# A change to a kernel

A Trainium2 kernel in raw Bass. Each change is traced through the code before it is run; then its result is given, and at the end why.

## The inputs

From the reference program:

~~~python
kernel_name = 'mk_lm_tower_d1_tok_ids4096_r4_9bf0c8'
~~~

The reference program's inputs, by name, type and shape:

~~~text
x: int32 [4, 512]
L0_tok_A: float32 [16, 50257]
L0_tok_B: float32 [1024, 16]
L0_attn_Wqk_w: float32 [256, 1024]
L0_attn_Wqk_b: float32 [256]
L0_attn_Wv_w: float32 [128, 1024]
L0_attn_Wv_b: float32 [128]
L0_attn_Wo_w: float32 [1024, 128]
L0_attn_Wo_b: float32 [1024]
L0_ffn_gate_q: int32 [3584, 1024]
L0_ffn_gate_s: float32 [3584, 8]
L0_ffn_up_q: int32 [3584, 1024]
L0_ffn_up_s: float32 [3584, 8]
L0_ffn_down_q: int32 [1024, 3584]
L0_ffn_down_s: float32 [1024, 28]
~~~

## The kernel

This version passes the check below. Parts that the changes do not touch are left out, as marked.

~~~python
from contextlib import ExitStack
import concourse.bass as bass
from concourse import mybir
ALU = mybir.AluOpType
ACT = mybir.ActivationFunctionType
AX = mybir.AxisListType
F32 = mybir.dt.float32
F16 = mybir.dt.float16
BF16 = mybir.dt.bfloat16
I32 = mybir.dt.int32
P = 128
def lm_tower_kernel(nc, ids, A_T, B_T, wqkv_T, qkv_b, wo_T, wo_b, gu_q, gu_s, dn_q, dn_s, out):
    NT = ids.shape[1]
    R, D = B_T.shape
    HD = wo_T.shape[0]
    H = 8
    E = HD // H
    KD = D // P
    NB = 4
    TB = NT // NB
    S = TB * P
# ... lines 22 to 24 left out
    EPS = 1e-5
    TERMS = 6
    KS = TERMS * E
    KX = KS + 3
    KM = KS + 2
    HG = 4
    VC = 32
    XS = 1024.0
    ctx = ExitStack()
    with ctx:
        def sb(name, shape, dt):
            return ctx.enter_context(nc.sbuf_tensor(name, shape, dt))
        def sem(name):
            return ctx.enter_context(nc.semaphore(name))
        hres = sb("hres", [P, NT, D], F32)
        xT = sb("xT", [P, NB, KD, 2, S], F16)
        wreg = sb("wreg", [P, 8 * D], F32)
        flat = wreg[:, :]
# ... lines 43 to 47 left out
        sums = sb("sums", [P, 11 * S], F32)
# ... lines 49 to 54 left out
        identf = sb("identf", [P, P], F32)
        identb = sb("identb", [P, P], BF16)
        ids_sb = sb("ids_sb", [P, NT], I32)
        low = sb("low", [P, NT, R], F32)
        lowx = sb("lowx", [P, NT, R], F32)
        lres = sums[:, 0:NT * R].rearrange("p (n r) -> p n r", n=NT)
        yl = sums[:, NT * R:2 * NT * R].rearrange("p (n r) -> p n r", n=NT)
        lpart = sums[:, 2 * NT * R:3 * NT * R].bitcast(BF16).rearrange("p (j n r) -> p j n r", j=2, n=NT)
        st1 = sb("st1", [P, TB, 2, 6], F32)
        mv1 = sb("mv1", [P, TB, 2], F32)
        rs1 = sb("rs1", [P, NT], F32)
# ... lines 66 to 68 left out
        mhalf = sb("mhalf", [P, NT], F32)
        nmax = sb("nmax", [P, 2, TB], F32)
        nparts = sb("nparts", [P, 2, 2, TB], BF16)
        rden = sb("rden", [P, TB, HG], F32)
# ... lines 73 to 78 stand in the diff
        wqkv = flat[:, 0:KD * 3 * HD].rearrange("p (k n) -> p k n", k=KD)
# ... lines 80 to 92 stand in the diff
        woT = zflat[:, 0:D]
        lowTs0 = zflat[:, D:2 * D].bitcast(BF16)
        lstack = hres[:, NT - 2, 0:NT * KX // 2].bitcast(BF16).rearrange("p (n c) -> p n c", n=NT)
        vend = 2 * D
        vx = hres[:, NT - 6:NT - 2, :].rearrange("p a c -> p (a c)")\
# ... lines 98 to 102 left out
        rtmp = sums[:, tend:tend + 2 * IT * KD].rearrange("p (n k) -> p n k", k=KD)
        rfloor = sums[:, tend + 2 * IT * KD:tend + 2 * IT * (KD + 1)]
        xs = sums[:, 0:2 * D].rearrange("p (n c) -> p n c", n=2)
        vheads = vx.rearrange("p t b h c -> p t (b h) c")
# ... lines 107 to 124 stand in the diff
            return sums[:, 5 * D:5 * D + S] if n % 2 else tz[:, 0, :]
        def htile(t):
# ... lines 127 to 132 left out
        def bank(i, n=1):
            return banks[:, i, :] if n == 1 else banks[:, i:i + n, :]
        def bankb(i):
            return banks[:, i, :].bitcast(BF16)
        ids_in = sem("ids_in")
        BT_in = sem("BT_in")
        bias_in = sem("bias_in")
        wqkv_in = sem("wqkv_in")
# ... lines 141 to 147 stand in the diff
        sall_made = sem("sall_made")
        spow_step = sem("spow_step")
        Bc_step = sem("Bc_step")
        BcT_ps = sem("BcT_ps")
        boparts_made = sem("boparts_made")
        Bc_made = sem("Bc_made")
        M_ps = sem("M_ps")
        chain = sem("chain")
        Bs_in = sem("Bs_in")
        Ms_in = sem("Ms_in")
        lstack_made = sem("lstack_made")
        lstackT_ps = sem("lstackT_ps")
        lowTs_made = sem("lowTs_made")
        y_ps = sem("y_ps")
        dve_step = sem("dve_step")
        waited = sem("waited")
        var1_made = sem("var1_made")
        rstd1_made = sem("rstd1_made")
        var2_made = sem("var2_made")
        rstd2_made = sem("rstd2_made")
        qkv_ps = sem("qkv_ps")
        part1_made = sem("part1_made")
        res1_made = sem("res1_made")
# ... lines 171 to 180 stand in the diff
        maxrow_ps = sem("maxrow_ps")
        maxrow_made = sem("maxrow_made")
# ... lines 183 to 224 left out
        def tiles(eng, slot, head, lag):
            turns = (NT - head) // TB
            for s in range(head):
                slot(s, s, 0)
            with eng.Fori(0, turns) as i:
                for r in range(head, head + TB):
                    slot(i * TB + r, r, i)
            for s in range(head + turns * TB, NT + lag):
                slot(s, s, 0)
        def tile_live(r, lag):
            return lag <= r < NT + lag
        NU = NB * H
# ... lines 237 to 276 left out
        def stand(eng):
            eng.sem_inc(waited, 1)
        @block.sync
        def _(sp):
            sp.dma_start(ids_sb[:, :], ids).then_inc(ids_in, 16)
            sp.dma_start(BT, B_T).then_inc(BT_in, 16)
            sp.dma_start(wqkv, wqkv_T.rearrange("(k p) n -> p k n", p=P)).then_inc(wqkv_in, 16)
            sp.dma_start(brow[:, 0, 0:3 * HD], qkv_b).then_inc(bias_in, 16)
            sp.dma_start(hres[:, NT - 1, D // 2:D // 2 + 2 * IT * KD].rearrange("p (b c) -> p b c", b=NBLK),
                         gu_s.rearrange("b p c -> p b c")).then_inc(sall_in, 16)
            sp.dma_start(ds_ld, dn_s).then_inc(sall_in, 16)
            sp.dma_start(bo[:, 0, :], wo_b.partition_broadcast(1)).then_inc(bo_in, 16)
            sp.dma_start(woT, wo_T).then_inc(wo_in, 16)
# ... lines 290 to 303 stand in the diff
                    stand(sp)
                sp.dma_start(qst[:, odd, :], src).then_inc(q_in[odd], 16)
# ... lines 306 to 311 left out
            for t in range(NT):
                sp.wait_ge(h_made, t + 1)
                sp.dma_start(hkeep[t * P:(t + 1) * P, :], hres[:, t, :]).then_inc(hkeep_out, 16)
# ... lines 315 to 324 left out
            for t in range(2 * TB, NT):
                sp.dma_start(htile(t), hkeep[t * P:(t + 1) * P, :]).then_inc(hkeep_in, 16)
            for x in range(2 * NT):
                t, j = tail_tile(x)
                if dve_tile(x):
                    sp.wait_ge(dve_out, dve_tiles(x) + 1)
                else:
                    sp.wait_ge(pool_out, x - dve_tiles(x) + 1)
                sp.dma_start(out[t * P:(t + 1) * P, j * S:(j + 1) * S], htile(t)[:, j * S:(j + 1) * S])\
                    .then_inc(out_done, 16)
            sp.wait_ge(out_done, 32 * NT)
        @block.gpsimd
        def _(pool):
            pool.memset(identf[:, :], 0.0).then_inc(ident_step, 1)
            pool.memset(identb[:, :], 0.0).then_inc(ident_step, 1)
            pool.wait_ge(ident_step, 2)
            for m in (identf, identb):
# ... lines 342 to 369 stand in the diff
                    pool.wait_ge(max_made, u * 2)
                    if u >= 3:
                        pool.wait_ge(maxrow_ps, u - 2)
# ... lines 373 to 378 stand in the diff
                stand(pool)
                pool.tensor_copy(dst, qst[:, odd, :]).then_inc(cast_made, 1)
            def set_scales(i, a):
                stand(pool)
                pool.tensor_copy(cur[:, a, :], tab[:, i, :] if isinstance(i, int) else
                                 tab[:, bass.ds(i, 1), :].rearrange("p a c -> p (a c)")).then_inc(cur_set, 1)
# ... lines 385 to 435 left out
            for n, x in enumerate([x for x in range(2 * NT) if not dve_tile(x)]):
# ... lines 437 to 439 left out
                pool.tensor_tensor(hv, hv, stages(n), ALU.add).then_inc(pool_out, 1)
        @block.scalar
        def _(act):
# ... lines 443 to 471 stand in the diff
                           bank(3)[:, 0:KD * IT].rearrange("p (h t) -> p h t", h=KD), ACT.Copy,
                           scale=spow[:, 7:8].bitcast(F32)).then_inc(dtab_made, 1)
            def head_slot(u):
                if group_out(u):
                    g = (u - OUT_LAG) // HG
                    act.wait_ge(pv_ps, g + 1)
                    if g:
                        act.wait_ge(oq_ps, g)
# ... lines 480 to 485 stand in the diff
                        act.activation(exps(u - 2)[:, k, :], bank(4 + k % 2), ACT.Exp).then_inc(ex_made, 1)
# ... lines 487 to 493 stand in the diff
                if has_cell(r):
                    if r % 2 == 0:
# ... lines 496 to 547 left out
        def _(dve):
            done = [0]
            def link(ins):
                done[0] += 1
                ins.then_inc(chain, 1)
                dve.wait_ge(chain, done[0])
            def fill(stack, parts):
                last = None
                for j, (a, c) in enumerate(((0, 3), (3, 5), (5, 6))):
                    last = dve.tensor_copy(stack[:, :, a:c, :],
                                           parts(j).unsqueeze(2).broadcast_to([P, stack.shape[1], c - a, E]))
                return last
            dve.wait_ge(BT_in, 16)
            dve.tensor_reduce(bmean[:, :], BT, AX.X, ALU.add).then_inc(Bc_step, 1)
            dve.wait_ge(Bc_step, 1)
            dve.tensor_scalar(bmean[:, :], bmean[:, :], 1.0 / D, None, ALU.mult).then_inc(Bc_step, 1)
            dve.wait_ge(Bc_step, 2)
            dve.tensor_scalar(BcT, BT, bmean[:, 0:1], None, ALU.subtract).then_inc(Bc_step, 1)
            link(dve.tensor_scalar(Bparts[:, 0, :], BT, 2.0, None, ALU.mult))
            link(dve.scalar_tensor_tensor(out=Bres, in0=BT, scalar=2.0, in1=Bparts[:, 0, :], op0=ALU.mult,
# ... lines 568 to 575 stand in the diff
            link(dve.tensor_tensor(bparts[:, 2, :], brow[:, 1, :], bparts[:, 1, :], ALU.subtract))
            dve.wait_ge(sall_in, 32)
            dve.memset(smax[:, :], 0.0).then_inc(smax_made, 1)
            dve.wait_ge(smax_made, 1)
            for m in range(2):
# ... lines 581 to 607 stand in the diff
            dve.wait_ge(spow_step, 2)
            dve.tensor_tensor(sexp[:, 6:7], sexp[:, 0:1], sexp[:, 1:2], ALU.add).then_inc(spow_step, 1)
            dve.wait_ge(spow_step, 3)
            dve.tensor_scalar(sexp[:, 7:8], sexp[:, 6:7], -114, 1, ALU.add, ALU.max).then_inc(spow_step, 1)
            dve.tensor_scalar(sexp[:, 5:6], sexp[:, 6:7], -1, 347, ALU.mult, ALU.add).then_inc(spow_step, 1)
            dve.wait_ge(spow_step, 5)
            dve.tensor_scalar(sexp[:, 7:8], sexp[:, 7:8], 254, None, ALU.min).then_inc(spow_step, 1)
            dve.tensor_scalar(sexp[:, 5:6], sexp[:, 5:6], 1, 254, ALU.max, ALU.min).then_inc(spow_step, 1)
# ... lines 616 to 674 stand in the diff
                low_ = rfloor.unsqueeze(2).broadcast_to([P, 2 * IT, KD])
# ... lines 676 to 701 left out
            def head_slot(u):
                if 8 <= u < 18:
                    scale_table(u - 8)
                if group_out(u - 1):
# ... lines 706 to 710 left out
                    dve.reciprocal(rden[:, :, :], oq[:, :, :, E]).then_inc(rden_made, 1)
# ... lines 712 to 715 left out
                for a in range(2):
                    if live(u, 0):
                        if a == 0 and u >= 2:
                            dve.wait_ge(nparts_made, 2 * (u - 1))
# ... lines 720 to 725 stand in the diff
                    if tile_live(r, 3):
                        t, b = (r - 3) % TB, i + (r - 3) // TB
                        dve.wait_ge(xhi_made, s * 2 - 5 + j)
                        xd = xT[:, b, 4 * j:4 * j + 4, :, t * P:(t + 1) * P]
                        dve.tensor_tensor(xd[:, :, 1, :], bank(6 + j)
                                          .rearrange("p (k s) -> p k s", k=4), xd[:, :, 0, :], ALU.subtract)\
                            .then_inc(xlo_made, 1)
# ... lines 733 to 794 left out
            def out_add(x):
                if x == 17:
                    dve.wait_ge(hkeep_in, 16 * NT)
                if dve_tile(x):
# ... lines 799 to 801 left out
                    dve.tensor_tensor(hv, bank(x % 4), hv, ALU.add).then_inc(dve_out, 1)
# ... lines 803 to 806 left out
        def _(pe):
            pe.wait_ge(ident_step, 4)
            pe.wait_ge(Bc_step, 3)
            for k in range(KD):
# ... lines 811 to 864 stand in the diff
                        if u:
# ... lines 866 to 870 left out
                def scores_t(k):
                    if live(u, 2):
                        if k == 0:
                            pe.wait_ge(maxrow_made, u - 1)
                        if u >= 3 or k >= 2:
# ... lines 876 to 881 stand in the diff
                if live(u, PV_LAG):
                    g, k = (u - PV_LAG) // HG, (u - PV_LAG) % HG
# ... lines 884 to 889 stand in the diff
                    if k == TB - 1:
                        x.then_inc(pv_ps, 1)
                if live(u, 1):
# ... lines 893 to 897 left out
                    for t in range(TB):
                        x = pe.matmul(bank(6)[KS:KM, t * P:(t + 1) * P], nparts[:, (u - 1) % 2, :, t],
                                      identb[:, :], start=True, stop=True)
                    x.then_inc(maxrow_ps, 1)
# ... lines 902 to 907 stand in the diff
                    if g:
                        pe.wait_ge(o_made, g)
                    pe.wait_ge(maxrow_made, min(u, NU))
                    for t in range(TB):
                        x = pe.transpose(bank(6)[:, t * P:(t + 1) * P], oraw[:, t * P:(t + 1) * P], identf[:, :])
                    x.then_inc(oq_ps, 1)
            pe.wait_ge(ones_set, 4)
            pe.wait_ge(dtab_made, 1)
            heads(head_slot)
            def norm_slot(s, r, i):
                if tile_live(r, 1):
# ... lines 919 to 929 left out
                if tile_live(r, 0):
                    pe.wait_ge(ocur_made, s + 1)
                    pe.transpose(bank(r % 2)[:, 0:HD], o_cur[:, r % 2, :], identf[:, :]).then_inc(oT_ps, 1)
                if tile_live(r, 3):
                    p = (r - 3) % 2
                    pe.wait_ge(xs_made, s - 2)
                    for j in range(2):
                        if r >= 4:
                            pe.wait_ge(xlo_made, s * 2 - 7 + j)
                        for k in range(4):
                            x = pe.transpose(bank(6 + j)[:, k * P:(k + 1) * P],
                                             xs[:, p, (4 * j + k) * P:(4 * j + k + 1) * P], identf[:, :])
# ... lines 942 to 948 stand in the diff
                t, j = tail_tile(x)
                if x == 0:
                    pe.wait_ge(z_made, 2 * CELLS)
                if x % 8 == 0:
                    pe.wait_ge(down_added, (CELLS - 2) * HALVES + KD * (x // 8 + 1))
# ... lines 954 to 1003 left out
def kernel(x, L0_tok_A, L0_tok_B, L0_attn_Wqk_w, L0_attn_Wqk_b, L0_attn_Wv_w, L0_attn_Wv_b, L0_attn_Wo_w,
# ... lines 1005 to 1011 left out
    D = L0_tok_B.shape[0]
    HD = L0_attn_Wv_w.shape[0]
    wqk = arr(L0_attn_Wqk_w).reshape(HD, 2, D)
    bqk = arr(L0_attn_Wqk_b).reshape(HD, 2)
    wqkv = np.concatenate([wqk[:, 0], wqk[:, 1], arr(L0_attn_Wv_w)], 0).T
# ... lines 1017 to 1045 left out
~~~

## The check

Each version is built for the chip and then run in the instruction-level simulator with its race detector on. The run must end, and the outputs must be finite and agree with the reference within bounds. A version can fail by a data race, a semaphore race, a deadlock, NaN or inf, wrong values, a read of memory that it has not written, or a refusal by the build. The simulator fills memory that was never written with NaN and refuses most reads of bytes that still belong to an earlier tile.

## Change 1, to the kernel above

~~~diff
--- before.py
+++ after.py
@@ -73,6 +73,9 @@
         bmean = sb("bmean", [R, 1], F32)
         Bc = sb("Bc", [P, KD, R], F32)
         smax = sb("smax", [P, 4], F32)
+        smaxT = sb("smaxT", [2, P], F32)
+        M = sb("M", [R, R], F32)
+        ones2 = sb("ones2", [2, S], BF16)
         sall = sb("sall", [P, 4], F32)
         sexp = sb("sexp", [P, 8], I32)
         spow = sb("spow", [P, 8], I32)
@@ -80,13 +83,13 @@
         BT = flat[0:R, 3072:4096]
         BcT = flat[0:R, 4096:5120]
         Bs = hres[:, NT - 1, 0:D // 2].bitcast(BF16)
-        MC = 3 * HD + R
-        Ms = flat[:, 6656:6656 + MC // 2].bitcast(BF16)
-        lowTs = flat[:, 6912:7936].bitcast(BF16)
-        part = flat[:, 0:768].bitcast(BF16).rearrange("p (n j c) -> p n j c", n=2, j=3)
-        res1 = flat[:, 1152:1664].rearrange("p (n c) -> p n c", n=2)
-        stk = flat[:, 1920:1920 + 2 * H * KX].bitcast(BF16).rearrange("p (n x h c) -> p n x h c", n=2, x=2, h=H)
-        qstack, kstack = stk[:, :, 0], stk[:, :, 1]
+        MC = 3 * HD
+        Ms = sums[:, 768:768 + MC // 2].bitcast(BF16)
+        lowTs = sums[:, D:2 * D].bitcast(BF16)
+        lowT = flat[0:R, 5120:5120 + D]
+        rows24 = hres[:, 2:5, :].rearrange("p a c -> p (a c)")
+        part = rows24[:, 0:3 * S].bitcast(BF16).rearrange("p (n j c) -> p n j c", n=2, j=3)
+        res = rows24[:, 3 * S:5 * S].rearrange("p (n c) -> p n c", n=2)
         exa = flat[:, 0:HG * TB * S].rearrange("p (n k s) -> p n k s", n=HG, k=TB)
         exb = hres[:, 0:2 * HG, :].rearrange("p a c -> p (a c)").rearrange("p (n k s) -> p n k s", n=HG, k=TB)
         zflat = zT[:, :, :, :, :].rearrange("p q a b c -> p (q a b c)").bitcast(F32)
@@ -107,18 +110,19 @@
         xflat = xT[:, :, :, :, :].rearrange("p a b c d -> p (a b c d)").bitcast(BF16)
         qT = xflat[:, 0:NB * H * S].rearrange("p (u s) -> p u s", s=S)
         kT = xflat[:, NB * H * S:2 * NB * H * S].rearrange("p (u s) -> p u s", s=S)
-        brow = hres[0:1, NT - 8, 0:2 * MC].rearrange("p (j c) -> p j c", j=2)
+        brow = hres[0:1, NT - 11, 0:2 * MC].rearrange("p (j c) -> p j c", j=2)
         bparts = hres[0:1, NT - 9, :].bitcast(BF16)[:, 0:3 * MC].rearrange("p (j c) -> p j c", j=3)
         bo = hres[0:1, 0:2, :]
-        boparts = hres[0:1, NT - 11:NT - 9, :].rearrange("p a c -> p (a c)").bitcast(BF16)[:, 0:3 * D]\
+        boparts = hres[0:1, NT - 8:NT - 6, :].rearrange("p a c -> p (a c)").bitcast(BF16)[:, 0:3 * D]\
             .rearrange("p (j c) -> p j c", j=3)
         Bres = hres[0:R, NT - 4, :]
         Bparts = hres[0:R, NT - 6:NT - 4, :].rearrange("p a c -> p (a c)").bitcast(BF16)[:, 0:3 * D]\
             .rearrange("p (j c) -> p j c", j=3)
         Mf = hres[0:R, NT - 13, 0:MC]
         Mres = hres[0:R, NT - 13, MC:2 * MC]
-        Mparts = hres[0:R, NT - 7, :].bitcast(BF16)[:, 0:3 * MC].rearrange("p (j c) -> p j c", j=3)
+        Mparts = hres[0:R, NT - 10, :].bitcast(BF16)[:, 0:3 * MC].rearrange("p (j c) -> p j c", j=3)
         ds_ld = hres[0:IT, NT - 14, :]
+        qkd = nc.dram_tensor("qkd", (NB, 2, 3, P, S), BF16, kind="Internal").ap()
         hkeep = nc.dram_tensor("hkeep", (NT * P, D), F32, kind="Internal").ap()
         xwords = xT[:, 0:2].rearrange("p b k j s -> p (b k j s)").bitcast(F32)
         def stages(n):
@@ -141,7 +145,20 @@
         wo_in = sem("wo_in")
         bo_in = sem("bo_in")
         sall_in = sem("sall_in")
-        low_in = sem("low_in")
+        low_in = [sem("low_in0"), sem("low_in1")]
+        lowT_ps = sem("lowT_ps")
+        lowT_made = sem("lowT_made")
+        M_made = sem("M_made")
+        smaxT_ps = sem("smaxT_ps")
+        smaxT_step = sem("smaxT_step")
+        sall_ps = sem("sall_ps")
+        qkv_M_ps = sem("qkv_M_ps")
+        Bsb_in = sem("Bsb_in")
+        ones_in = sem("ones_in")
+        ones2_set = sem("ones2_set")
+        qk_out = [sem("qk_out0"), sem("qk_out1")]
+        qk_in = [sem(f"qk_in{b}") for b in range(NB)]
+        qk_in0b = sem("qk_in0b")
         ident_step = sem("ident_step")
         ones_set = sem("ones_set")
         smax_made = sem("smax_made")
@@ -171,10 +188,6 @@
         part2_made = sem("part2_made")
         part3_made = sem("part3_made")
         v_made = sem("v_made")
-        stacks_made = sem("stacks_made")
-        stackT_ps = sem("stackT_ps")
-        qT_made = sem("qT_made")
-        kT_made = sem("kT_made")
         score_ps = sem("score_ps")
         max_made = sem("max_made")
         nparts_made = sem("nparts_made")
@@ -290,14 +303,42 @@
             sp.wait_ge(chain, 4)
             for g, j in enumerate((0, 1, 2, 0, 1, 0)):
                 sp.dma_start(Bs[g * R:(g + 1) * R, :], Bparts[:, j, :]).then_inc(Bs_in, 16)
-            sp.wait_ge(chain, 14)
-            for g, j in enumerate((0, 1, 2, 0, 1, 0)):
+            sp.wait_ge(ones2_set, 1)
+            sp.dma_start(kT[KS:KM, :, :], ones2[:, :].unsqueeze(1).broadcast_to([2, NU, S])).then_inc(ones_in, 16)
+            sp.wait_ge(chain, 12)
+            for g, j in ((0, 0), (2, 2), (4, 1)):
                 sp.dma_start(Ms[g * R:(g + 1) * R, :], Mparts[:, j, :]).then_inc(Ms_in, 16)
             for j in range(3):
                 sp.dma_start(Ms[KS + j:KS + j + 1, :], bparts[:, j, :]).then_inc(Ms_in, 16)
+            def store_parts(i):
+                sp.wait_ge(part3_made, i + 1)
+                sp.dma_start(qkd[i // 2, i % 2].rearrange("j p s -> p j s"), part[:, i % 2, :, :])\
+                    .then_inc(qk_out[i % 2], 16)
+            def load_stack(i, h0, h1, signal):
+                b, x = i // 2, i % 2
+                sp.wait_ge(qk_out[i % 2], 16 * (b + 1))
+                dst = (qT, kT)[x][:, b * H + h0:b * H + h1, :]
+                for r, j in enumerate(((0, 0, 0, 1, 1, 2), (0, 1, 2, 0, 1, 0))[x]):
+                    sp.dma_start(dst[r * E:(r + 1) * E], qkd[b, x, j].rearrange("(h e) s -> e h s", h=H)[:, h0:h1, :])\
+                        .then_inc(signal, 16)
+            store_parts(0)
+            store_parts(1)
+            for i in range(2):
+                load_stack(i, 0, 4, qk_in[0])
+            for i in range(2):
+                load_stack(i, 4, 8, qk_in0b)
+            store_parts(2)
+            store_parts(3)
+            for i in range(2, 4):
+                load_stack(i, 0, H, qk_in[1])
             sp.wait_ge(boparts_made, 1)
             for j in range(3):
-                sp.dma_start(Bs[KS + j:KS + j + 1, :], boparts[:, j, :]).then_inc(Bs_in, 16)
+                sp.dma_start(Bs[KS + j:KS + j + 1, :], boparts[:, j, :]).then_inc(Bsb_in, 16)
+            for b in range(2, NB):
+                for i in range(2 * b, 2 * b + 2):
+                    store_parts(i)
+                for i in range(2 * b, 2 * b + 2):
+                    load_stack(i, 0, H, qk_in[b])
             def load(n, odd, src):
                 if not isinstance(n, int) or n >= 2:
                     sp.wait_ge(cast_made, n - 1)
@@ -342,28 +383,34 @@
                 pool.affine_select(out=m[:, :], in_=m[:, :], compare_op=ALU.not_equal, fill=1.0, base=0,
                                    pattern=[[-1, P]], channel_multiplier=1).then_inc(ident_step, 1)
             pool.wait_ge(ids_in, 16)
-            for t in range(NT):
-                pool.indirect_dma_start(out=low[:, t, :], out_offset=None, in_=A_T,
-                                        in_offset=bass.IndirectOffsetOnAxis(ap=ids_sb[:, t:t + 1], axis=0))\
-                    .then_inc(low_in, 16)
+            def gather(t0, t1):
+                for t in range(t0, t1):
+                    pool.indirect_dma_start(out=low[:, t, :], out_offset=None, in_=A_T,
+                                            in_offset=bass.IndirectOffsetOnAxis(ap=ids_sb[:, t:t + 1], axis=0))\
+                        .then_inc(low_in[t // 8], 16)
+            def rstd1(f):
+                pool.wait_ge(var1_made, f + 1)
+                v = rs1[:, f * 8:f * 8 + 8]
+                pool.tensor_tensor(v, v, mhalf[:, f * 8:f * 8 + 8], ALU.pow).then_inc(rstd1_made, 1)
+            def low_part(i):
+                pool.wait_ge(part2_made, i + 1)
+                pool.tensor_tensor(part[:, i % 2, 2, :], res[:, i % 2, :], part[:, i % 2, 1, :],
+                                   ALU.subtract).then_inc(part3_made, 1)
+            gather(0, 8)
             pool.memset(mhalf[:, :], -0.5).then_inc(ones_set, 1)
-            pool.wait_ge(smax_made, 2)
-            pool.partition_all_reduce(sall[:, 0:2], smax[:, 0:2], P, bass.bass_isa.ReduceOp.max)\
-                .then_inc(sall_made, 1)
-            pool.wait_ge(ones_set, 2)
-            pool.wait_ge(var1_made, 1)
-            pool.tensor_tensor(rs1[:, :], rs1[:, :], mhalf[:, :], ALU.pow).then_inc(rstd1_made, 1)
-            pool.wait_ge(Bs_in, 16 * (TERMS + 3))
+            pool.wait_ge(ones_set, 1)
+            gather(8, 13)
+            rstd1(0)
+            gather(13, NT)
+            low_part(0)
+            low_part(1)
+            rstd1(1)
+            low_part(2)
+            low_part(3)
+            pool.wait_ge(Bs_in, 16 * TERMS)
             vc = vx.rearrange("p t b h c -> p (t b h) c")
             pool.memset(vc[:, :, E:E + 1], 1.0).then_inc(ones_set, 1)
             pool.memset(vc[:, :, E + 1:VC], 0.0).then_inc(ones_set, 1)
-            def qkv_slot(s, r, i):
-                if tile_live(r, 1):
-                    p = (r - 1) % 2
-                    pool.wait_ge(part2_made, s)
-                    pool.tensor_tensor(part[:, p, 2, :], res1[:, p, :], part[:, p, 1, :],
-                                       ALU.subtract).then_inc(part3_made, 1)
-            tiles(pool, qkv_slot, 4, 3)
             def head_slot(u):
                 if live(u, 1):
                     m, np_ = nmax[:, (u - 1) % 2, :], nparts[:, (u - 1) % 2]
@@ -373,6 +420,8 @@
                     pool.tensor_copy(np_[:, 0, :], m).then_inc(nparts_made, 1)
                     pool.wait_ge(nparts_made, 2 * u - 1)
                     pool.tensor_tensor(np_[:, 1, :], m, np_[:, 0, :], ALU.subtract).then_inc(nparts_made, 1)
+                if 1 <= u <= 6 and (u - 1) % 3 < 2:
+                    low_part(4 + (u - 1) // 3 * 2 + (u - 1) % 3)
             heads(head_slot)
             def cast(n, odd, dst):
                 pool.wait_ge(q_in[odd], (n // 2 if isinstance(n, int) else n[0]) * 16 + 16)
@@ -443,29 +492,38 @@
             act.wait_ge(BcT_ps, 1)
             act.activation(Bc[:, :, :].rearrange("p k r -> p (k r)"), bank(6)[:, 0:KD * R], ACT.Copy)\
                 .then_inc(Bc_made, 1)
-            for c, dst in enumerate((lowTs0, lowTs)):
-                for a in range(2):
-                    act.wait_ge(lstackT_ps, 2 * c + a + 1)
-                    act.activation(dst[0:KX, a * 1024:(a + 1) * 1024], bankb(4 + a)[0:KX, :], ACT.Copy)\
-                        .then_inc(lowTs_made, 1)
-            def qkv_slot(s, r, i):
-                p = r % 2
-                if tile_live(r, 0):
-                    if r >= 2:
-                        act.wait_ge(stacks_made, s - 1)
-                    act.wait_ge(qkv_ps, s + 1)
-                    act.activation(part[:, p, 0, :], bank(p)[:, 0:2 * HD], ACT.Copy).then_inc(part1_made, 1)
-                if tile_live(r, 3):
-                    t, b = (r - 3) % TB, i + (r - 3) // TB
-                    act.wait_ge(stackT_ps, s - 2)
-                    act.activation(kT[0:KX, bass.ds(b * H, H), t * P:(t + 1) * P] if not isinstance(s, int) else
-                                   kT[0:KX, b * H:(b + 1) * H, t * P:(t + 1) * P],
-                                   bankb(5 + 2 * (1 - p))[0:KX, :].rearrange("p (h s) -> p h s", h=H), ACT.Copy)\
-                        .then_inc(kT_made, 1)
-                if tile_live(r, 0):
-                    act.wait_ge(res1_made, s + 1)
-                    act.activation(part[:, p, 1, :], res1[:, p, :], ACT.Copy).then_inc(part2_made, 1)
-            tiles(act, qkv_slot, 4, 3)
+            def copy_lowT(f):
+                act.wait_ge(lowT_ps, f + 1)
+                act.activation(lowT, bank(4, 2)[0:R].rearrange("p a c -> p (a c)"), ACT.Copy).then_inc(lowT_made, 1)
+            def copy_stack(n, dst, f, k):
+                act.wait_ge(lstackT_ps, n + 1)
+                act.activation(dst[0:KX, f * 1024:(f + 1) * 1024], bankb(k)[0:KX, :], ACT.Copy)\
+                    .then_inc(lowTs_made, 1)
+            def high(i, k):
+                act.wait_ge(qkv_ps, i // 2 * 3 + i % 2 + 1)
+                if i >= 2:
+                    act.wait_ge(qk_out[i % 2], 16 * (i // 2))
+                act.activation(part[:, i % 2, 0, :], bank(k), ACT.Copy).then_inc(part1_made, 1)
+            def mid(i):
+                act.wait_ge(res1_made, i + 1)
+                act.activation(part[:, i % 2, 1, :], res[:, i % 2, :], ACT.Copy).then_inc(part2_made, 1)
+            act.wait_ge(chain, 12)
+            for g, j in ((1, 1), (3, 0), (5, 0)):
+                act.dma_start(Ms[g * R:(g + 1) * R, :], Mparts[:, j, :]).then_inc(Ms_in, 16)
+            copy_lowT(0)
+            copy_stack(0, lowTs, 0, 6)
+            high(0, 7)
+            high(1, 2)
+            mid(0)
+            mid(1)
+            copy_lowT(1)
+            high(2, 1)
+            high(3, 2)
+            mid(2)
+            mid(3)
+            copy_stack(1, lowTs, 1, 6)
+            copy_stack(2, lowTs0, 0, 4)
+            copy_stack(3, lowTs0, 1, 5)
             act.wait_ge(dsT_ps, 1)
             act.wait_ge(spow_step, 9)
             act.activation(tab[:, :, 2 * KD:3 * KD].rearrange("p t h -> p h t"),
@@ -480,6 +538,14 @@
                     act.activation(oraw[:, :], bank(7), ACT.Copy).then_inc(oraw_made, 1)
                 if live(u, 2) and u >= 2 + 2 * HG:
                     act.wait_ge(pv_ps, (u - 2 - 2 * HG) // HG + 1)
+                if u == 6:
+                    act.wait_ge(Bsb_in, 48)
+                    act.wait_ge(Ms_in, 16 * (TERMS + 3))
+                    act.wait_ge(ones_in, 16)
+                    for r in range(2):
+                        act.wait_ge(qk_out[r], 16 * NB)
+                if 1 <= u <= 6 and (u - 1) % 3 < 2:
+                    mid(4 + (u - 1) // 3 * 2 + (u - 1) % 3)
                 for k in range(TB):
                     if live(u, 2):
                         act.wait_ge(scoreT_ps, (u - 2) * TB + k + 1)
@@ -487,7 +553,8 @@
                     if k == 1 and live(u, 1):
                         act.wait_ge(maxrow_ps, u)
                         act.activation(qT[KS:KM, u - 1, :], bank(6)[KS:KM, :], ACT.Copy).then_inc(maxrow_made, 1)
-            act.wait_ge(Bs_in, 16 * (TERMS + 3))
+                if u < 6 and u % 3 < 2:
+                    high(4 + u // 3 * 2 + u % 3, 7)
             heads(head_slot)
             def slot(s, r, i):
                 a = r // 2 % 2
@@ -568,8 +635,8 @@
                                           op1=ALU.subtract))
             link(dve.tensor_copy(Bparts[:, 1, :], Bres))
             link(dve.tensor_tensor(Bparts[:, 2, :], Bres, Bparts[:, 1, :], ALU.subtract))
+            dve.memset(ones2[:, :], 1.0).then_inc(ones2_set, 1)
             dve.wait_ge(bias_in, 16)
-            link(dve.memset(brow[:, 0, 3 * HD:MC], 0.0))
             link(dve.tensor_copy(bparts[:, 0, :], brow[:, 0, :]))
             link(dve.tensor_tensor(brow[:, 1, :], brow[:, 0, :], bparts[:, 0, :], ALU.subtract))
             link(dve.tensor_copy(bparts[:, 1, :], brow[:, 1, :]))
@@ -581,27 +648,56 @@
                 x = dve.tensor_reduce(smax[:, m:m + 1], gs[:, :, m, :], AX.XY, ALU.max, apply_absolute_value=True)
             x.then_inc(smax_made, 1)
             dve.wait_ge(M_ps, 1)
+            dve.tensor_copy(M[:, :], bank(2)[0:R, 0:R]).then_inc(M_made, 1)
+            dve.memset(lstack[:, :, KS:KX], 1.0).then_inc(ones_set, 1)
+            dve.wait_ge(smaxT_ps, 1)
+            dve.reduce_max(smax[0:2, 2:3], bank(1)[0:2, 0:P], AX.X).then_inc(smaxT_step, 1)
+            dve.wait_ge(smaxT_step, 1)
+            dve.tensor_copy(smaxT[:, :], smax[0:2, 2:3].broadcast_to([2, P])).then_inc(smaxT_step, 1)
+            dve.wait_ge(qkv_M_ps, 1)
             link(dve.tensor_copy(Mf, bank(7)[0:R, 0:MC]))
             link(dve.tensor_copy(Mparts[:, 0, :], Mf))
             link(dve.tensor_tensor(Mres, Mf, Mparts[:, 0, :], ALU.subtract))
             link(dve.tensor_copy(Mparts[:, 1, :], Mres))
             link(dve.tensor_tensor(Mparts[:, 2, :], Mres, Mparts[:, 1, :], ALU.subtract))
-            for p in range(2):
-                dve.memset(kstack[:, p, :, KS:KX], 1.0)
-            dve.memset(lstack[:, :, KS:KX], 1.0).then_inc(ones_set, 1)
-            def low_stack(src):
-                lv = lstack[:, :, 0:KS].rearrange("p n (r e) -> p n r e", r=TERMS)
-                link(dve.tensor_copy(lpart[:, 0], src))
-                link(dve.tensor_tensor(lres[:, :, :], src, lpart[:, 0], ALU.subtract))
-                link(dve.tensor_copy(lpart[:, 1], lres[:, :, :]))
+            def low_stack(src, f):
+                n0 = f * 8
+                lv = lstack[:, n0:n0 + 8, 0:KS].rearrange("p n (r e) -> p n r e", r=TERMS)
+                lp, lr = lpart[:, :, n0:n0 + 8, :], lres[:, n0:n0 + 8, :]
+                link(dve.tensor_copy(lp[:, 0], src[:, n0:n0 + 8, :]))
+                link(dve.tensor_tensor(lr, src[:, n0:n0 + 8, :], lp[:, 0], ALU.subtract))
+                link(dve.tensor_copy(lp[:, 1], lr))
                 for a, c, j in ((0, 3, 0), (3, 5, 1)):
-                    dve.tensor_copy(lv[:, :, a:c, :], lpart[:, j].unsqueeze(2).broadcast_to([P, NT, c - a, R]))
-                dve.tensor_tensor(lv[:, :, 5, :], lres[:, :, :], lpart[:, 1], ALU.subtract)\
-                    .then_inc(lstack_made, 1)
-            dve.wait_ge(low_in, 16 * NT)
-            low_stack(low[:, :, :])
-            dve.wait_ge(sall_made, 1)
-            dve.tensor_single_scalar(sexp[:, 0:2], sall[:, 0:2].bitcast(I32), 23, ALU.logical_shift_right)\
+                    dve.tensor_copy(lv[:, :, a:c, :], lp[:, j].unsqueeze(2).broadcast_to([P, 8, c - a, R]))
+                dve.tensor_tensor(lv[:, :, 5, :], lr, lp[:, 1], ALU.subtract).then_inc(lstack_made, 1)
+            def var1(f):
+                n0, v = f * 8, rs1[:, f * 8:f * 8 + 8]
+                dve.wait_ge(y_ps, f + 1)
+                dve.wait_ge(low_in[f], 16 * 8)
+                link(dve.tensor_tensor(yl[:, n0:n0 + 8, :], bank(0)[:, n0 * R:(n0 + 8) * R]
+                                       .rearrange("p (n r) -> p n r", n=8), low[:, n0:n0 + 8, :], ALU.mult))
+                link(dve.tensor_reduce(v, yl[:, n0:n0 + 8, :], AX.X, ALU.add))
+                link(dve.tensor_scalar(v, v, 0.0, 4.0 / D, ALU.max, ALU.mult))
+                dve.tensor_scalar(v, v, EPS, None, ALU.add).then_inc(var1_made, 1)
+            def scaled_stack(f):
+                n0 = f * 8
+                dve.wait_ge(rstd1_made, f + 1)
+                link(dve.scalar_tensor_tensor(out=lowx[:, n0:n0 + 8, :], in0=low[:, n0:n0 + 8, :], scalar=2.0,
+                                              in1=rs1[:, n0:n0 + 8].unsqueeze(2).broadcast_to([P, 8, R]),
+                                              op0=ALU.mult, op1=ALU.mult))
+                low_stack(lowx[:, :, :], f)
+            def residue(i, k):
+                if i >= 2:
+                    dve.wait_ge(part3_made, i - 1)
+                dve.wait_ge(part1_made, i + 1)
+                dve.tensor_tensor(res[:, i % 2, :], bank(k), part[:, i % 2, 0, :], ALU.subtract).then_inc(res1_made, 1)
+            def values(b, k):
+                dve.wait_ge(qkv_ps, b * 3 + 3)
+                dve.tensor_scalar(vx[:, :, b, :, 0:E], bank(k).rearrange("p (t h e) -> p t h e", t=TB, h=H),
+                                  float(HD) ** -0.5, None, ALU.mult).then_inc(v_made, 1)
+            var1(0)
+            dve.wait_ge(sall_ps, 1)
+            dve.tensor_single_scalar(sexp[:, 0:2], bank(1)[:, P:P + 2].bitcast(I32), 23, ALU.logical_shift_right)\
                 .then_inc(spow_step, 1)
             dve.wait_ge(spow_step, 1)
             dve.tensor_scalar(sexp[:, 0:2], sexp[:, 0:2], 64, None, ALU.max).then_inc(spow_step, 1)
@@ -616,59 +712,31 @@
             dve.wait_ge(spow_step, 7)
             dve.tensor_single_scalar(spow[:, 5:6], sexp[:, 5:6], 23, ALU.logical_shift_left).then_inc(spow_step, 1)
             dve.tensor_single_scalar(spow[:, 7:8], sexp[:, 7:8], 23, ALU.logical_shift_left).then_inc(spow_step, 1)
-            dve.wait_ge(y_ps, 1)
-            link(dve.tensor_tensor(yl[:, :, :], bank(0)[:, 0:NT * R].rearrange("p (n r) -> p n r", n=NT),
-                                   low[:, :, :], ALU.mult))
-            link(dve.tensor_reduce(rs1[:, :], yl[:, :, :], AX.X, ALU.add))
-            link(dve.tensor_scalar(rs1[:, :], rs1[:, :], 0.0, 4.0 / D, ALU.max, ALU.mult))
-            dve.tensor_scalar(rs1[:, :], rs1[:, :], EPS, None, ALU.add).then_inc(var1_made, 1)
-            dve.wait_ge(bo_in, 16)
-            link(dve.tensor_copy(boparts[:, 0, :], bo[:, 0, :]))
-            link(dve.tensor_tensor(bo[:, 1, :], bo[:, 0, :], boparts[:, 0, :], ALU.subtract))
-            link(dve.tensor_copy(boparts[:, 1, :], bo[:, 1, :]))
-            dve.tensor_tensor(boparts[:, 2, :], bo[:, 1, :], boparts[:, 1, :], ALU.subtract)\
-                .then_inc(boparts_made, 1)
-            dve.wait_ge(rstd1_made, 1)
-            dve.wait_ge(lstackT_ps, 2)
-            link(dve.scalar_tensor_tensor(out=lowx[:, :, :], in0=low[:, :, :], scalar=2.0,
-                                          in1=rs1[:, :].unsqueeze(2).broadcast_to([P, NT, R]),
-                                          op0=ALU.mult, op1=ALU.mult))
-            low_stack(lowx[:, :, :])
-            def qkv_slot(s, r, i):
-                if tile_live(r, 0):
-                    p = r % 2
-                    t, b = r % TB, i + r // TB
-                    if r >= 2:
-                        dve.wait_ge(part3_made, s - 1)
-                    dve.wait_ge(part1_made, s + 1)
-                    dve.tensor_tensor(res1[:, p, :], bank(p)[:, 0:2 * HD], part[:, p, 0, :],
-                                      ALU.subtract).then_inc(res1_made, 1)
-                    dve.tensor_scalar(vx[:, t, b, :, 0:E], bank(p)[:, 2 * HD:3 * HD]
-                                      .rearrange("p (h e) -> p h e", h=H), float(HD) ** -0.5, None, ALU.mult)\
-                        .then_inc(v_made, 1)
-                if tile_live(r, 1):
-                    p = (r - 1) % 2
-                    dve.wait_ge(part3_made, s)
-                    if r >= 3:
-                        dve.wait_ge(stackT_ps, s - 2)
-                    stand(dve)
-                    qs = qstack[:, p, :, 0:KS].rearrange("p h (r e) -> p h r e", r=TERMS)
-                    ks = kstack[:, p, :, 0:KS].rearrange("p h (r e) -> p h r e", r=TERMS)
-                    def pt(j, x):
-                        return part[:, p, j, x * HD:(x + 1) * HD].rearrange("p (h e) -> p h e", h=H)
-                    fill(qs, lambda j: pt(j, 0))
-                    dve.tensor_copy(ks[:, :, 0:6:3, :], pt(0, 1).unsqueeze(2).broadcast_to([P, H, 2, E]))
-                    dve.tensor_copy(ks[:, :, 5, :], pt(0, 1))
-                    dve.tensor_copy(ks[:, :, 1:5:3, :], pt(1, 1).unsqueeze(2).broadcast_to([P, H, 2, E]))
-                    dve.tensor_copy(ks[:, :, 2, :], pt(2, 1)).then_inc(stacks_made, 1)
-                if tile_live(r, 3):
-                    t, b = (r - 3) % TB, i + (r - 3) // TB
-                    dve.wait_ge(stackT_ps, s - 2)
-                    dve.tensor_copy(qT[0:KS, bass.ds(b * H, H), t * P:(t + 1) * P] if not isinstance(s, int) else
-                                    qT[0:KS, b * H:(b + 1) * H, t * P:(t + 1) * P],
-                                    bankb(4 + 2 * ((r - 3) % 2))[0:KS, :].rearrange("p (h s) -> p h s", h=H))\
-                        .then_inc(qT_made, 1)
-            tiles(dve, qkv_slot, 4, 3)
+            scaled_stack(0)
+            dve.wait_ge(Bs_in, 16 * TERMS)
+            residue(0, 7)
+            residue(1, 2)
+            values(0, 6)
+            residue(2, 1)
+            residue(3, 2)
+            values(1, 7)
+            var1(1)
+            scaled_stack(1)
+            for f in range(2):
+                dve.wait_ge(lstackT_ps, f + 1)
+                low_stack(low[:, :, :], f)
+            def bo_parts(n):
+                if n == 0:
+                    dve.wait_ge(bo_in, 16)
+                    dve.wait_ge(Ms_in, 16 * (TERMS + 3))
+                    link(dve.tensor_copy(boparts[:, 0, :], bo[:, 0, :]))
+                elif n == 1:
+                    link(dve.tensor_tensor(bo[:, 1, :], bo[:, 0, :], boparts[:, 0, :], ALU.subtract))
+                elif n == 2:
+                    link(dve.tensor_copy(boparts[:, 1, :], bo[:, 1, :]))
+                else:
+                    dve.tensor_tensor(boparts[:, 2, :], bo[:, 1, :], boparts[:, 1, :], ALU.subtract)\
+                        .then_inc(boparts_made, 1)
             def scale_table(n):
                 gk = gs[:, :, :, :].rearrange("p t m k -> p (t m) k")
                 tv = tab[:, :, 0:2 * KD].rearrange("p t (m k) -> p t m k", m=2)
@@ -720,6 +788,13 @@
                         dve.wait_ge(score_ps, u * 2 + a + 1)
                         dve.reduce_max(nmax[:, u % 2, 2 * a:2 * a + 2], bank(2 * a, 2), AX.X, negate=True)\
                             .then_inc(max_made, 1)
+                if u < 6:
+                    if u % 3 < 2:
+                        residue(4 + u // 3 * 2 + u % 3, 7)
+                    else:
+                        values(2 + u // 3, 7)
+                if u < 4:
+                    bo_parts(u)
             heads(head_slot)
             def norm_slot(s, r, i):
                 def low_part(j):
@@ -811,54 +886,76 @@
                 i = pe.transpose(bank(6)[:, k * R:(k + 1) * R], BcT[:, k * P:(k + 1) * P], identf[0:R, 0:R])
             i.then_inc(BcT_ps, 1)
             pe.wait_ge(Bc_made, 1)
+            for k in range(KD):
+                i = pe.matmul(bank(2)[0:R, 0:R], Bc[:, k, :], Bc[:, k, :], start=(k == 0), stop=(k == KD - 1))
+            i.then_inc(M_ps, 1)
             pe.wait_ge(wqkv_in, 16)
             for k in range(KD):
-                pe.matmul(bank(7)[0:R, 0:3 * HD], Bc[:, k, :], wqkv[:, k, :], start=(k == 0), stop=(k == KD - 1))
-            for k in range(KD):
-                i = pe.matmul(bank(7)[0:R, 3 * HD:MC], Bc[:, k, :], Bc[:, k, :], start=(k == 0),
-                              stop=(k == KD - 1))
-            i.then_inc(M_ps, 1)
+                i = pe.matmul(bank(7)[0:R, 0:MC], Bc[:, k, :], wqkv[:, k, :], start=(k == 0), stop=(k == KD - 1))
+            i.then_inc(qkv_M_ps, 1)
             pe.wait_ge(sall_in, 32)
             for k in range(KD):
                 i = pe.transpose(bank(3)[:, k * IT:(k + 1) * IT], ds_ld[:, k * P:(k + 1) * P], identf[0:IT, 0:IT])
             i.then_inc(dsT_ps, 1)
-            def transpose_low(count):
-                pe.wait_ge(lstack_made, count)
-                for n in range(NT):
-                    i = pe.transpose(bankb(4 + n // 8)[0:KX, n % 8 * P:(n % 8 + 1) * P], lstack[:, n, :],
-                                     identb[:, :])
-                    if n % 8 == 7:
-                        i.then_inc(lstackT_ps, 1)
-                pe.wait_ge(lowTs_made, 2 * count)
+            pe.wait_ge(smax_made, 2)
+            pe.transpose(bank(1)[0:2, 0:P], smax[:, 0:2], identf[:, :]).then_inc(smaxT_ps, 1)
+            def transpose_low(f):
+                pe.wait_ge(low_in[f], 16 * 8)
+                if f:
+                    pe.wait_ge(lowT_made, f)
+                for n in range(8):
+                    i = pe.transpose(bank(4 + n // 4)[0:R, n % 4 * P:(n % 4 + 1) * P], low[:, f * 8 + n, :],
+                                     identf[:, :])
+                i.then_inc(lowT_ps, 1)
+            def gram(f):
+                pe.wait_ge(lowT_made, f + 1)
+                pe.wait_ge(M_made, 1)
+                for n in range(8):
+                    c = (f * 8 + n) * R
+                    i = pe.matmul(bank(0)[:, c:c + R], lowT[:, n * P:(n + 1) * P], M[:, :], start=True, stop=True)
+                i.then_inc(y_ps, 1)
+            def transpose_stack(n, f, k):
+                pe.wait_ge(lstack_made, n + 1)
+                for t in range(8):
+                    i = pe.transpose(bankb(k)[0:KX, t * P:(t + 1) * P], lstack[:, f * 8 + t, :], identb[:, :])
+                i.then_inc(lstackT_ps, 1)
+            def project(b, m, k):
+                x = lowTs[0:KX, b * S:(b + 1) * S]
+                if m < 2:
+                    pe.matmul(bank(k), Ms[0:KX, m * HD:(m + 1) * HD], x, start=True, stop=True).then_inc(qkv_ps, 1)
+                else:
+                    for t in range(TB):
+                        i = pe.matmul(bank(k)[:, t * HD:(t + 1) * HD], x[:, t * P:(t + 1) * P],
+                                      Ms[0:KX, 2 * HD:3 * HD], start=True, stop=True)
+                    i.then_inc(qkv_ps, 1)
+            transpose_low(0)
+            pe.wait_ge(smaxT_step, 2)
+            pe.matmul(bank(1)[:, P:P + 2], smaxT[:, :], identf[0:2, 0:2], start=True, stop=True).then_inc(sall_ps, 1)
+            gram(0)
             pe.wait_ge(ones_set, 2)
+            transpose_stack(0, 0, 6)
+            pe.wait_ge(lowTs_made, 1)
+            pe.wait_ge(Ms_in, 16 * (TERMS + 3))
+            pe.wait_ge(chain, 12)
+            project(0, 0, 7)
+            project(0, 1, 2)
+            project(0, 2, 6)
             transpose_low(1)
-            pe.wait_ge(Ms_in, 16 * (TERMS + 3))
-            for n in range(NT):
-                i = pe.matmul(bank(0)[:, n * R:(n + 1) * R], lowTs0[0:KS, n * P:(n + 1) * P],
-                              Ms[0:KS, 3 * HD:MC], start=True, stop=True)
-            i.then_inc(y_ps, 1)
-            transpose_low(2)
-            def qkv_slot(s, r, i):
-                if tile_live(r, 0):
-                    if r >= 2:
-                        pe.wait_ge(v_made, s - 1)
-                    pe.matmul(bank(r % 2)[:, 0:3 * HD], lowTs[0:KX, bass.ds(s * P, P)] if not isinstance(s, int) else
-                              lowTs[0:KX, s * P:(s + 1) * P], Ms[0:KX, 0:3 * HD], start=True, stop=True)\
-                        .then_inc(qkv_ps, 1)
-                if tile_live(r, 2):
-                    pe.wait_ge(stacks_made, s - 1)
-                    if r >= 4:
-                        pe.wait_ge(qT_made, s - 3)
-                        pe.wait_ge(kT_made, s - 3)
-                    for j, (st, rows) in enumerate(((qstack, KS), (kstack, KX))):
-                        for h in range(H):
-                            x = pe.transpose(bankb(4 + 2 * (r % 2) + j)[0:rows, h * P:(h + 1) * P],
-                                             st[:, r % 2, h, 0:rows], identb[:, :])
-                    x.then_inc(stackT_ps, 1)
-            tiles(pe, qkv_slot, 4, 3)
-            pe.wait_ge(qT_made, NT)
-            pe.wait_ge(kT_made, NT)
-            pe.wait_ge(v_made, NT)
+            pe.wait_ge(spow_step, 1)
+            project(1, 0, 1)
+            pe.wait_ge(res1_made, 2)
+            project(1, 1, 2)
+            project(1, 2, 7)
+            gram(1)
+            pe.wait_ge(v_made, 1)
+            transpose_stack(1, 1, 6)
+            pe.wait_ge(lowT_made, 2)
+            transpose_stack(2, 0, 4)
+            transpose_stack(3, 1, 5)
+            pe.wait_ge(lowTs_made, 4)
+            pe.wait_ge(v_made, 2)
+            pe.wait_ge(res1_made, 4)
+            pe.wait_ge(ones_in, 16)
             def head_slot(u):
                 def scores(a):
                     if live(u, 0):
@@ -876,6 +973,10 @@
                             pe.wait_ge(ex_made, (u - 2) * TB + k - 1)
                         pe.matmul(bank(4 + k % 2), kT[0:KM, u - 2, k * P:(k + 1) * P],
                                   qT[0:KM, u - 2, :], start=True, stop=True).then_inc(scoreT_ps, 1)
+                if u < NU and u % H == 0:
+                    pe.wait_ge(qk_in[u // H], 16 * 2 * TERMS)
+                if u == 4:
+                    pe.wait_ge(qk_in0b, 16 * 2 * TERMS)
                 scores_t(0)
                 scores(0)
                 scores_t(1)
@@ -884,6 +985,8 @@
                     pe.wait_ge(ex_made, TB * (HG * (g + 1) - 1) + k + 1)
                     if k == 0 and g:
                         pe.wait_ge(oraw_made, g)
+                    elif k == 0:
+                        pe.wait_ge(v_made, NB)
                     for j in range(HG):
                         x = pe.matmul(bank(7)[VC * j:VC * (j + 1), :], vheads[:, k, g * HG + j, :],
                                       exps(g * HG + j)[:, k, :], start=(k == 0), stop=(k == TB - 1))
@@ -902,6 +1005,11 @@
                 scores_t(2)
                 scores(1)
                 scores_t(3)
+                if u < 6:
+                    if u:
+                        pe.wait_ge(res1_made, 4 + (u // 3) * 2 + min(u % 3, 2))
+                        pe.wait_ge(v_made, 2 + u // 3)
+                    project(2 + u // 3, u % 3, 7)
                 if group_out(u):
                     g = (u - OUT_LAG) // HG
                     pe.wait_ge(oraw_made, g + 1)
@@ -942,7 +1050,8 @@
                         x.then_inc(xsT_ps, 1)
             pe.wait_ge(wo_in, 16)
             pe.wait_ge(ex_made, NU * TB)
-            pe.wait_ge(Bs_in, 16 * (TERMS + 3))
+            pe.wait_ge(Bs_in, 16 * TERMS)
+            pe.wait_ge(Bsb_in, 48)
             tiles(pe, norm_slot, 5, 4)
             pe.wait_ge(xlo_made, NT * 2)
             def transpose_out(x):
~~~

### Trace

1. The hunks, in the diff's order.
- Buffers: `smaxT`, `M` and `ones2` are added. `MC` drops from `3 * HD + R` to `3 * HD`. `Ms` and `lowTs` move into `sums`, `part`/`res` into hres rows 2-4, and `lowT` is new in `flat`.
- hres rows: `brow`, `boparts` and `Mparts` move to rows 5, 8-9 and 6. The DRAM tensor `qkd` is new.
- Semaphores: the `low_in` pair, `lowT_ps`, `smaxT_*`, `sall_ps`, `qkv_M_ps`, `Bsb_in`, `ones_in`, `qk_out` and `qk_in` arrive. The stack semaphores go.
- SP: waits `chain` 12, loads three `Mparts` groups, stores parts to `qkd`, reloads them as qT/kT, and moves the `boparts` load between block 1 and blocks 2-3.
- Pool: split gathers, `rstd1` halves, `low_part`.
- ACT: three `Ms` DMAs, `copy_lowT`, `high`, `mid`, and waits at u=6.
- DVE: the linked memset of `brow` goes; `residue`, `values` and `bo_parts` enter the head slots.
- PE: Gram matrix through `M`, scale maximum through bank 1, projections into banks 7, 2, 6 and 1, later ones inside head slots 0-5.

2. Sizes. `bank(7)[0:R, 0:MC]` held `3*HD + R` columns in one 512-column bank. `kT[KS:KM]` takes `2` rows, and `Bs` groups of R rows fill KS = 6*E, so R = E. `part` of `3*S` words split into n=2, j=3 gives 512 bf16 each, which matches `bank(k)`. The NT*R words of `lres`, `yl` and `lpart` with NT=16, R=16 take sums 0:768. `Ms` at 768:960 and `lowTs` at 1024:2048 do not meet them. hres rows 2-4 hold 1536 + 1024 words out of 3072. These fits close.

3. New operands. The `smax` transpose writes `bank(1)[0:2, 0:P]`. DVE reduces it, then copies a broadcast into `smaxT`. PE waits `smaxT_step` 2 before its matmul into `bank(1)[:, P:P + 2]`, and DVE reads that after `sall_ps` 1. PSUM is read only by DVE and ACT here, and written by PE, as the Trainium skill's PSUM page allows. `M` is read after `M_made`. `ones2` is read by DMA after `ones2_set`. These close.

4. The `chain` count. Is 12 the right constant in `sp.wait_ge(chain, 12)`? `link` increments once per call. The B block: `Bparts[:, 0]`, `Bres`, `Bparts[:, 1]`, `Bparts[:, 2]` make 1-4, agreeing with `sp.wait_ge(chain, 4)`. Before the change the bias block had the memset plus four links (5-9) and the M block five (10-14), agreeing with the old 14. After it, the bias block is 5-8: `bparts` 0, `brow` row 1, `bparts` 1, `bparts` 2. The M block is then 9 `Mf`, 10 `Mparts` 0, 11 `Mres`, 12 `Mparts` 1, 13 `Mparts` 2. The total is 13, while three waits use 12.

5. Which of the three waits needs 13?
- ACT: `for g, j in ((1, 1), (3, 0), (5, 0))` reads `Mparts` 1 and 0, finished at 12 and 10. That closes.
- PE: `pe.wait_ge(chain, 12)` guards `project(0, 0, 7)`, which overwrites bank 7. DVE's last read of that bank is link 9, so that closes. The full `Ms_in` wait covers the DMAs.
- SP: `for g, j in ((0, 0), (2, 2), (4, 1))`. Its second DMA reads `Mparts[:, 2, :]`, which is written by link 13.

6. Does anything else hold the SP read behind link 13? `link` makes DVE wait for chain 12 before issuing link 13. SP waits for the same value. Both are released by the same increment, and neither waits for the other. SP's preceding waits are `chain` 4 and `ones2_set` 1; both are satisfied long before the M block, so SP sits at the 12 wait. It then issues the j=0 DMA and directly the j=2 DMA. The first carries only `.then_inc(Ms_in, 16)`, on which SP does not wait. The Trainium skill's DMA page says DMA engines do not wait on semaphores themselves; the sequencer's wait is the only gate. So DVE's write of `Mparts[:, 2, :]` and the DMA's read of the same bytes are unordered. This is a data race present on every schedule.

7. Remaining places. SP's stores: `store_parts(i)` waits `part3_made` i+1, and ACT's `high(i)` waits `qk_out[i % 2]` at `16 * (i // 2)` before reusing a slot. For i=2: 16, store 0. For i=4 at u=0: 32, store 2, which SP issues before `sp.wait_ge(boparts_made, 1)`. For i=6 at u=3: 48, store 4, which SP issues after that wait.

8. Who makes `boparts_made`? Only `bo_parts(3)`, in DVE's slot u=3, after `residue(6, 7)` in the same slot (`if u < 6` precedes `if u < 4`). `residue(6)` waits `part1_made` 7. The increments are four before the heads, then `high(4)`, `high(5)` and `high(6)`, so 7 is `high(6)`. `high(6)` waits for store 4, store 4 for `boparts_made`, and `boparts_made` for `residue(6)`. The cycle is closed, so the run could not end either, but it is reached only at head slot 3, long after step 6.

9. Other semaphores. `Ms_in` gets nine increments of 16 from SP and ACT, and every waiter asks for the full 144. `low_in[f]` takes eight gathers and is awaited at 128. `qk_in[0]` takes 12 DMAs and is awaited at 192. Full counts avoid the shared-semaphore hazard of the DMA page. `Bsb_in` takes three and is awaited at 48. These close.

10. PSUM neighbours. `project(0, 2, 6)` follows `lowTs_made` 1, so ACT has left bank 6. `project(1, 1, 2)` follows `res1_made` 2, so DVE has left bank 2. `project(1, 2, 7)` needs residue 0 done on bank 7, covered by the same wait. `project(1, 0, 1)` follows `spow_step` 1, after the read of bank 1. `transpose_stack(1, 1, 6)` follows `v_made` 1. No collision is found.

11. Weighing. Two faults follow from printed lines: the unordered read of `Mparts[:, 2, :]` in the setup, and the cycle through `boparts_made` at slot u=3. The race comes first in time and does not depend on the schedule. The forecast is that the race detector stops on DVE's write of `Mparts` part 2 against SP's DMA; were it not to stop there, the run would hang.

Verdict before the run: it fails with a data race (chance of passing: 2 in 100).

### Result

The version failed with a semaphore race.

~~~text
SemaphoreRace: DVE (I-2419) increments semaphore 127:ones_set from 1 to 2 and is not ordered after Pool (I-406)'s wait for it >= 1, which can be met by Pool (I-403) (incremented it to 1) and also by this update: on hardware the wait may pass after either.
~~~

## Trying a fix

Semaphore 127, `ones_set`, has two writers that can come before Pool's first wait passes: I-403, Pool's `mhalf` memset, and I-2419, DVE's `lstack` memset. The change lowered Pool's wait (I-406) from 2 to 1. Nothing orders DVE's increment after that wait or after I-403, so either increment could satisfy it, and `rstd1` might read `mhalf` unwritten. The wait must count both. It is only needed before `rstd1(0)`, whose `var1_made` already follows the `lstack` memset on DVE; placing it after `gather(8, 13)` leaves those gathers free. Two hidden faults are mended too: SP's `chain` wait needs 13 (trace steps 4 to 6), and `bo_parts(3)` must precede `residue(6, 7)` to break the cycle of step 8.

~~~diff
--- before.py
+++ after.py
@@ -306,5 +306,5 @@
             sp.wait_ge(ones2_set, 1)
             sp.dma_start(kT[KS:KM, :, :], ones2[:, :].unsqueeze(1).broadcast_to([2, NU, S])).then_inc(ones_in, 16)
-            sp.wait_ge(chain, 12)
+            sp.wait_ge(chain, 13)
             for g, j in ((0, 0), (2, 2), (4, 1)):
                 sp.dma_start(Ms[g * R:(g + 1) * R, :], Mparts[:, j, :]).then_inc(Ms_in, 16)
@@ -399,6 +399,6 @@
             gather(0, 8)
             pool.memset(mhalf[:, :], -0.5).then_inc(ones_set, 1)
-            pool.wait_ge(ones_set, 1)
             gather(8, 13)
+            pool.wait_ge(ones_set, 2)
             rstd1(0)
             gather(13, NT)
@@ -789,4 +789,6 @@
                         dve.reduce_max(nmax[:, u % 2, 2 * a:2 * a + 2], bank(2 * a, 2), AX.X, negate=True)\
                             .then_inc(max_made, 1)
+                if u < 4:
+                    bo_parts(u)
                 if u < 6:
                     if u % 3 < 2:
@@ -794,6 +796,4 @@
                     else:
                         values(2 + u // 3, 7)
-                if u < 4:
-                    bo_parts(u)
             heads(head_slot)
             def norm_slot(s, r, i):
~~~

Pool's wait now counts both early increments; the two later ones follow it on Pool and, through `low_part(0)`, follow PE's wait for 2. The `lstack` memset needs nothing from Pool after `ident_step`, so no cycle arises there. SP's read follows link 13, and `boparts_made` no longer depends on `high(6)`. Total link counts stay the same. The remaining risk is another hidden fault in such a large change, partly in left-out lines; passing looks more likely than not. Chance of passing: 75 in 100.

The patched version passed the check.

The pass confirms the patched program under the check, not on a chip; no run tried the SP or DVE hunk alone. The wait for 2 cures the fault without over-ordering: `var1_made` already brings the `lstack` memset before `rstd1(0)`. "The wait must count both" is too strong: a semaphore for `mhalf` alone serves, if PE's waits for 2 and 4 on `ones_set` drop by one. `bo_parts(3)` "must precede" is too: moving SP's `boparts` block also breaks the cycle. In slots 0 and 1 `residue` now waits behind `bo_parts`.

## Why change 1 failed

A wait for at least a count proves a particular write only if no other increments can make up that count first. An increment left uncounted is safe when it is ordered after the wait, or after the increments that the wait counted. This follows from how the semaphore counts.

The passing kernel waited for 2. Before Pool's later increments only two exist, so 2 required both.

Harm on a chip is not settled. If DVE's increment releases the wait, `rstd1(0)` loses its fence. However, the memset and the `pow` both start at partition 0, so each core reads partitions that it wrote itself. The Trainium skill's GPSIMD page states its stale-read hazard for partitions that a different core wrote.

The trace in hindsight. Step 9 went wrong by omission. Under "Other semaphores" it recounted `Ms_in`, `low_in`, `qk_in[0]` and `Bsb_in`, and never `ones_set`; step 1 did not list it either. The diff prints `pool.wait_ge(ones_set, 2)` turning into `pool.wait_ge(ones_set, 1)`, and DVE's increment on the same semaphore.

Step 11 then assumed that the `Mparts` race comes first. On DVE the `lstack` memset stands before `dve.wait_ge(qkv_M_ps, 1)` and links 9 to 13, so the semaphore fault is met earlier.

Steps 4 to 6 and step 8 hold by the printed code, but no run showed either fault: the failing run stopped before them, and the patched version mended both together with the first. Of the three waits for 12, only SP's needed 13, as step 5 found; the patched version passes with PE's and ACT's left at 12.

To carry over. When a change alters a wait's threshold, or adds or moves a wait or an increment, list every increment of that semaphore on every engine. Check that each one that the wait does not count is ordered after the wait, or after the increments that it counts.
